# A change to a kernel

A Trainium2 kernel in raw Bass. Each change is traced through the code before it is run; then its result is given, and at the end why.

## The inputs

The reference program's inputs, by name, type and shape:

~~~text
x: float32 [32, 128, 128]
ctx_1024: float32 [32, 128, 128]
mask_BxS2_bf0: bool [32, 128]
g_xattn: float32 [1]
g_ffn: float32 [1]
L0_xattn_Wq: float32 [128, 1024]
L0_xattn_Wk: float32 [128, 1024]
L0_xattn_Wv: float32 [128, 1024]
L0_xattn_Wo: float32 [1024, 128]
L0_xattn_bo: float32 [128]
L0_ffn_W_fc: float32 [512, 128]
L0_ffn_b_fc: float32 [512]
L0_ffn_A_fc: float32 [16, 128]
L0_ffn_B_fc: float32 [512, 16]
L0_ffn_W_proj: float32 [128, 512]
L0_ffn_b_proj: float32 [128]
L0_ffn_A_proj: float32 [16, 512]
L0_ffn_B_proj: float32 [128, 16]
~~~

## The kernel

This version passes the check below. Parts that the changes do not touch are left out, as marked.

~~~python
from contextlib import ExitStack
import concourse.bass as bass
import concourse.mybir as mybir
import numpy as np
F32 = mybir.dt.float32
F32R = mybir.dt.float32r
ALU = mybir.AluOpType
ACT = mybir.ActivationFunctionType
AX = mybir.AxisListType
P = 128
BATCHES, HEADS, DH = 32, 16, 64
INNER = HEADS * DH
FF, RANK = 512, 16
CHUNKS = FF // P
# ... lines 15 to 21 stand in the diff
ROUND = 12582912.0
# ... lines 23 to 29 stand in the diff
FIRST_JOBS = [("qk", 0), ("qk", 1), ("qk", 2), ("qk", 3)]
LAST_JOBS = [("v", 0), ("v", 1)]
def there(i, c, end=BATCHES, per=BODY):
    return not isinstance(i, int) or 0 <= per * i + c < end
def pair_there(i, c, ahead):
    return there(i, c // 2 + ahead, PAIRS, BODY // 2)
def jobs_of(i, c):
# ... lines 37 to 43 stand in the diff
        def sb(name, shape, dt=F32):
            return st.enter_context(nc.sbuf_tensor(name, shape, dt))
# ... lines 46 to 57 stand in the diff
        v = sb("v", [P, 2, 2, INNER])
# ... lines 59 to 64 left out
        stats = sb("stats", [P, 4, 6])
        meanvar = sb("meanvar", [P, 4, 2])
        rstd = sb("rstd", [P, 4])
        power = sb("power", [P, 4])
        Wq_hi = sb("Wq_hi", [P, INNER], F32R)
        Wq_lo = sb("Wq_lo", [P, INNER], F32R)
        Wk_hi = sb("Wk_hi", [P, INNER], F32R)
        Wk_lo = sb("Wk_lo", [P, INNER], F32R)
# ... lines 73 to 77 left out
        Wf = sb("Wf", [P, 2, FF])
        Wt = sb("Wt", [P, 2, FF])
# ... lines 80 to 90 left out
        wscale = sb("wscale", [P, 4])
# ... lines 92 to 108 stand in the diff
         gbias_ready, lora_ready, wprep, wmax_turned, w1_hi_ready,
         w12_ready) = (sem(n) for n in (
# ... lines 111 to 125 stand in the diff
             "f_out", "f_resid", "stored"))
        passed = sem("passed")
        block = st.enter_context(nc.Block())
        X_b = X[:, :].rearrange("p (b d) -> p b d", d=P)
        HALF = INNER // 2
        def place(j, e):
            return 4 * (2 * (j // 4) + e) + j % 4
# ... lines 133 to 145 stand in the diff
                         .to_broadcast([P, 1])).then_inc(ld_gate, 16)
            sp.dma_start(gbias[:, 0, :], bo.rearrange("(a b) -> a b", a=1)
# ... lines 148 to 156 stand in the diff
            sp.dma_start(Wf[:, 1, :], W_proj).then_inc(ld_ffn, 16)
            sp.dma_start(Afc[:, :], A_fc).then_inc(ld_lora, 16)
            sp.dma_start(Apr[:, :], A_proj).then_inc(ld_lora, 16)
            sp.dma_start(BfcT[:, :], B_fc).then_inc(ld_lora, 16)
            sp.dma_start(BprT[:, :], B_proj).then_inc(ld_lora, 16)
            sp.dma_start(bfc[:, :], b_fc).then_inc(ld_lora, 16)
# ... lines 163 to 166 left out
            for n in range(2):
                b = BATCHES - 4 + 2 * n
                sp.wait_ge(f_out, GROUPS + n)
                sp.dma_start(out[:, b * P:(b + 2) * P], X[:, b * P:(b + 2) * P]).then_inc(stored, 16)
            sp.wait_ge(stored, 16 * (GROUPS + 1))
        @block.gpsimd
        def _(pool):
# ... lines 174 to 193 stand in the diff
            def normalise(i, c, g):
                pool.wait_ge(inv_done, 4 * (4 * i + c) + g + 1)
# ... lines 196 to 228 stand in the diff
                pool.wait_ge(wv_hi, n + 1)
                cut = slice(HALF * n, HALF * n + HALF)
                pool.tensor_tensor(Wv_lo[:, cut], Wv_raw[:, cut], Wv_hi[:, cut].bitcast(F32),
                                   ALU.subtract).then_inc(wv_lo, 1)
            def gate_biases():
                pool.wait_ge(gates_ready, 1)
                pool.wait_ge(ld_bias, 32)
                pool.tensor_tensor(gbias[:, :, :], gbias[:, :, :],
# ... lines 237 to 253 stand in the diff
            def group_rstd(c):
                pool.wait_ge(f_stats, 5 * c + 5)
                pool.tensor_tensor(rstd[:, :], meanvar[:, :, 1], power[:, :], ALU.pow)\
                    .then_inc(f_rstd, 1)
            def group_resid(c):
                pool.wait_ge(f_norm, c + 1)
                xg = X_b[:, 4 * c:4 * c + 4, :]
                pool.tensor_tensor(xg, xg, gbias[:, 1:2, :].to_broadcast([P, 4, P]), ALU.add)\
                    .then_inc(f_resid, 1)
            def weight_1_lo():
                pool.wait_ge(w1_hi_ready, 1)
                pool.tensor_tensor(W1_lo[:, :], Wt[:, 0, :], W1_hi[:, :].bitcast(F32), ALU.subtract)\
                    .then_inc(w12_ready, 1)
            def weight_2():
                pool.wait_ge(wprep, 14)
                pool.tensor_tensor(W2T[:, :, :].rearrange("p c d -> p (c d)"), Wt[:, 1, :],
# ... lines 270 to 277 stand in the diff
                if b in (28, 30, 32):
                    group_resid((b - 28) // 2)
            for c in range(3, GROUPS):
                group_rstd(c)
# ... lines 282 to 299 stand in the diff
                               ACT.Copy).then_inc(qk_out, 1)
            def exps(i, c, g):
                act.wait_ge(masked_done, 4 * (4 * i + c) + g + 1)
                for h in range(4 * g, 4 * g + 4):
                    e = act.activation(prob[:, c % 2, h, :], prob[:, c % 2, h, :], ACT.Exp,
                                       bias=rowmin[:, c % 2, h:h + 1], scale=-1.0,
# ... lines 306 to 323 left out
            def slot(i, c, filler=None):
# ... lines 325 to 348 left out
                if there(i, c):
# ... lines 350 to 363 stand in the diff
                               ACT.Copy).then_inc(qk_out, 2)
# ... lines 365 to 371 stand in the diff
            for c in range(LEAD):
                slot(0, c)
            with act.Fori(0, LOOPS) as i:
# ... lines 375 to 388 left out
            fillers = {26: weight_1_hi, 31: lambda: turned_hi(0), 32: lambda: turned_hi(1)}
# ... lines 390 to 398 left out
        def _(dve):
            def pair_stats(i, c):
                k = 5 * (2 * i + c)
                for r in range(2):
                    dve.bn_stats(stats[:, 2 * (c % 2) + r, :],
                                 X[:, bass.ds((4 * i + 2 * c + r) * P, P)]).then_inc(ln_stats, 1)
                dve.wait_ge(ln_stats, k + 2)
                dve.sem_inc(passed, 1)
                for r in range(2):
                    s = 2 * (c % 2) + r
                    dve.bn_aggr(meanvar[:, s, :], stats[:, s, :]).then_inc(ln_stats, 1)
# ... lines 410 to 431 stand in the diff
                    .then_inc(v_out, 1)
            def values_copy(i, c, which):
                bank = FIRST_V[which] if isinstance(i, int) and 4 * i + c == 0 \
                    else A[jobs_of(i, c).index(("v", which)) % 4]
                v_copy(i, c // 2, 2 * (c % 2) + which, bank)
            def batch_bias(i, c):
                if c >= 2 or not isinstance(i, int):
                    dve.wait_ge(masked_done, 4 * (4 * i + c - 2) + 4)
                dve.scalar_tensor_tensor(out=bias[:, c % 2, :],
                                         in0=maskb[:, bass.ds((4 * i + c) * P, P)], scalar=BIG,
                                         in1=causal[:, :], op0=ALU.mult, op1=ALU.max)\
                    .then_inc(bias_done, 1)
# ... lines 444 to 449 stand in the diff
                dve.sem_inc(passed, 1)
# ... lines 451 to 457 stand in the diff
                dve.wait_ge(exp_done, 4 * (4 * i + c) + g + 1)
                cut = slice(4 * g, 4 * g + 4)
                dve.reciprocal(invsum[:, c % 2, cut], rowsum[:, c % 2, cut]).then_inc(inv_done, 1)
# ... lines 461 to 471 left out
            def add_y(i, c):
                dve.wait_ge(y_done, 4 * i + c + 1)
                dve.wait_ge(resid_done, 2 * i + c // 2 + 1)
                xb = X[:, bass.ds((4 * i + c) * P, P)]
                dve.tensor_tensor(xb, O0[:, 0:P], xb, ALU.add).then_inc(x_done, 1)
            def second_copy(j):
                dve.wait_ge(qk_done, FEATS + j + 1)
                dve.tensor_copy(qk[:, 1, j], A[j][:, :].rearrange("p (a t) -> p a t", a=2))\
# ... lines 480 to 486 stand in the diff
                inverse(0, 0, 0)
# ... lines 488 to 493 left out
            def slot(i, c, filler=None):
# ... lines 495 to 500 left out
                    mask_max(i, c, 1)
# ... lines 502 to 508 stand in the diff
                    mask_max(i, c, 2)
                    mask_max(i, c, 3)
                if there(i, c + 1):
# ... lines 512 to 519 stand in the diff
                    probT_copy(i, c - 1, 3)
                if there(i, c - 2) and not pair_there(i, c, 1):
                    add_y(i, c - 2)
                soon = not pair_there(i, c, 1)
                if there(i, c):
                    values_copy(i, c, 0)
                    if soon:
                        values_copy(i, c, 1)
# ... lines 528 to 575 stand in the diff
            first_qk_copy(5)
            first_qk_copy(7)
# ... lines 578 to 582 left out
            def weight_range(n):
                dve.wait_ge(ld_ffn, 32)
                dve.tensor_reduce(wabs[:, n:n + 1], Wf[:, n, :], AX.X, ALU.max,
                                  apply_absolute_value=True).then_inc(wprep, 1)
            def weight_max():
                dve.wait_ge(wmax_turned, 1)
                dve.tensor_reduce(wmax[:, :], O1[0:2, 0:P], AX.X, ALU.max).then_inc(wprep, 1)
                dve.wait_ge(wprep, 3)
                dve.tensor_copy(wrow[:, :], wmax[:, 0:1].to_broadcast([2, P])).then_inc(wprep, 1)
            def weight_scale():
                dve.wait_ge(wmax_turned, 2)
                dve.tensor_scalar(wscale[:, 0:2], O1[:, 0:2], 1.0 / QMAX, None, ALU.mult)\
# ... lines 595 to 613 stand in the diff
                    slot(i, c)
            def add_lora(n):
                dve.wait_ge(wprep, 12)
# ... lines 617 to 620 left out
            def group_stats(c):
                k = 5 * c
                for b in range(4):
                    s = dve.bn_stats(stats[:, b, :], X[:, (4 * c + b) * P:(4 * c + b + 1) * P])
                    s.then_inc(f_stats, 1) if b in (1, 3) else None
                dve.wait_ge(f_stats, k + 2)
                dve.sem_inc(passed, 1)
                for b in range(4):
                    s = dve.bn_aggr(meanvar[:, b, :], stats[:, b, :])
                    s.then_inc(f_stats, 1) if b in (1, 3) else None
                dve.wait_ge(f_stats, k + 4)
                dve.tensor_scalar(meanvar[:, :, 1], meanvar[:, :, 1], EPS, None, ALU.add)\
                    .then_inc(f_stats, 1)
            def group_norm(c):
# ... lines 635 to 642 stand in the diff
                                          meanvar[:, b, 0:1], rstd[:, b:b + 1],
                                          ALU.subtract, ALU.mult)
                n.then_inc(f_norm, 1)
            def turned_lo(c):
                dve.wait_ge(f_hi, c + 1)
                dve.tensor_tensor(tT_lo[:, c % 2], TURN_X[c][:, :], tT_hi[:, c % 2].bitcast(F32),
                                  ALU.subtract).then_inc(f_lo, 1)
            def group_out(c):
                dve.wait_ge(f_resid, c + 1)
                if c < GROUPS - 1:
                    dve.wait_ge(f_down, c + 1)
                    xg = X[:, 4 * c * P:(4 * c + 4) * P]
                    dve.tensor_tensor(xg, T[c % 2][:, :], xg, ALU.add).then_inc(f_out, 1)
                    return
                for n in range(2):
                    dve.wait_ge(f_down, c + 1 + n)
# ... lines 659 to 672 stand in the diff
                    dve.wait_ge(x_done, 4)
# ... lines 674 to 699 left out
        def _(pe):
            def split3(dst, w_hi, w_lo, m_hi, m_lo):
# ... lines 702 to 712 stand in the diff
                       tT_hi[:, c % 2, 0:2 * P], tT_lo[:, c % 2, 0:2 * P])
                split3(bank[:, 2 * P:4 * P], Wk_hi[:, cut], Wk_lo[:, cut],
                       tT_hi[:, c % 2, 2 * P:4 * P], tT_lo[:, c % 2, 2 * P:4 * P]).then_inc(qk_done, 1)
            def project_v(i, c, w, bank):
                keys = slice((2 + w // 2) * P, (3 + w // 2) * P)
# ... lines 718 to 720 left out
            def job(i, c, n):
                (kind, which), r, b = jobs_of(i, c)[n], c % 2, 4 * i + c
                pair = c // 2 + (kind == "qk")
                if n < 4:
                    pe.wait_ge(masked_done, 4 * b + n + 1)
                else:
# ... lines 727 to 734 stand in the diff
            def scores(i, c, half=range(FEATS)):
                r, par = c % 2, c // 2 % 2
                if half[0] == 0 and isinstance(i, int) and 4 * i + c == 1:
                    pe.wait_ge(qk_out, FEATS + 4)
                elif half[0] == 0 and not (isinstance(i, int) and 4 * i + c == 0):
                    if pair_there(i, c - 1, 1):
                        pe.wait_ge(qk_out, FEATS * (2 * i + (c - 1) // 2 + 1) + 4 * ((c - 1) % 2) + 4)
                    else:
                        pe.wait_ge(masked_done, 4 * (4 * i + c))
# ... lines 744 to 751 stand in the diff
# ... lines 752 to 785 left out
            def project(i, c, part=range(FEATS)):
                b = 4 * i + c
                pe.wait_ge(headT_done, 2 * b + 2)
                if isinstance(i, int) and b == 0:
                    pe.wait_ge(wo_ready, 1)
                for j in part:
                    m = pe.matmul(O0[:, 0:P], headT[:, j * P:j * P + P], Wo_sb[:, j, :],
# ... lines 793 to 799 stand in the diff
                if isinstance(i, int) and 4 * i + c == 1:
                    scores(0, 1, range(4))
                    pe.wait_ge(qk1_dve, 2)
# ... lines 803 to 825 left out
# ... lines 826 to 840 stand in the diff
                for n in part:
                    s = pe.matmul(FIRST_BANKS[j][:, t], w[n][:, cut], m[n][:, 0, t],
                                  start=(n == 0), stop=(n == 2))
                return s
# ... lines 845 to 865 stand in the diff
                    pe.wait_ge(qk_out, 2)
                if j == 7:
                    pe.wait_ge(qk0_dve, 1)
# ... lines 869 to 879 stand in the diff
            pe.wait_ge(qk0_dve, 4)
            scores(0, 0, range(4, FEATS))
            pe.wait_ge(wv_lo, 2)
            project_v(0, 0, 1, FIRST_V[1])
# ... lines 884 to 888 left out
            def lora_ba(n):
                pe.wait_ge(ld_lora, 80)
                if n == 0:
                    m = pe.matmul(O1[:, :], Afc[:, :], BfcT[:, :], start=True, stop=True)
                else:
                    for c in range(CHUNKS):
                        m = pe.matmul(O1[:, c * P:c * P + P], Apr[:, c * P:c * P + P], BprT[:, :],
                                      start=True, stop=True)
                m.then_inc(lora_ready, 1)
            def turn_range():
                pe.wait_ge(wprep, 2)
                pe.transpose(O1[0:2, 0:P], wabs[:, :], ident[:, :]).then_inc(wmax_turned, 1)
            def turn_max():
# ... lines 902 to 925 left out
            def downs(c):
# ... lines 927 to 931 left out
                for t in range(4):
# ... lines 933 to 937 left out
                    for f in range(CHUNKS):
                        m = pe.matmul(dst, hid[:, c % 2, f, t * P:t * P + P], W2T[:, f, :],
# ... lines 940 to 946 stand in the diff
                    ups(0, range(2))
                slot(LOOPS, b - LAST, fillers.get(b))
            ups(1)
            slot(LOOPS, BATCHES + 1 - LAST)
            turn_x(2)
            downs(0)
            for c in range(2, GROUPS):
                ups(c)
                if c + 1 < GROUPS:
# ... lines 956 to 969 stand in the diff
        a = a.T.reshape(CHUNKS, P, P).transpose(1, 0, 2).reshape(P, FF)
    elif name == "L0_ffn_b_fc":
        a = a.reshape(CHUNKS, P).T
# ... lines 973 to 985 stand in the diff
    args.append(nc.dram_tensor("out", (P, BATCHES * P), F32, kind="ExternalOutput").ap())
    build(nc, *args)
    r = run_bass_kernel_spmd(nc, [arrays], core_ids=[0])
    return np.ascontiguousarray(r.results[0]["out"].reshape(P, BATCHES, P).transpose(1, 0, 2))
~~~

## The check

Each version is built for the chip and then run in the instruction-level simulator with its race detector on. The run must end, and the outputs must be finite and agree with the reference within bounds. A version can fail by a data race, a semaphore race, a deadlock, NaN or inf, wrong values, a read of memory that it has not written, or a refusal by the build. The simulator fills memory that was never written with NaN and refuses most reads of bytes that still belong to an earlier tile. The race detector takes semaphore waits and drains, with what follows from them, as order. Queue order serves between TensorE's matmuls and transposes, except in the row-tile case below; on another engine it does not order a compute instruction's write after an earlier compute instruction's read, whatever the distance. It also counts as data races, when nothing orders them, two engines on one PSUM bank and 32-partition quadrant, reads included; two matmuls from different row tiles of one tiling mode into one bank and quadrant; and two Pool instructions in which different Q7 cores both read or both write the same 16 partitions, the cores being counted from each operand's start partition. A wait on an engine's compute instruction covers its earlier compute instructions. Most reads of SBUF or PSUM bytes last written under another tensor's name are refused, padding included.

## Change 1, to the kernel above

~~~diff
--- before.py
+++ after.py
@@ -15,7 +15,7 @@
 FEATS = INNER // P
 SCALE = DH ** -0.5
 EPS = 1e-5
-BIG = 2.0 ** 127
+BIG = 2.0 ** 118
 FMAX = float(np.finfo(np.float32).max)
 QMAX = 127.0
 LORA_SCALE = 2.0
@@ -23,7 +23,7 @@
 PAIRS = BATCHES // 2
 BODY = 4
 LEAD = 2
-LOOPS = 4
+LOOPS = 3
 LAST = BODY * LOOPS
 GROUPS = BATCHES // 4
 JOBS = [("qk", 0), ("qk", 1), ("v", 0), ("qk", 2), ("qk", 3), ("v", 1)]
@@ -37,7 +37,7 @@
     if isinstance(i, int) and BODY * i + c == 0:
         return FIRST_JOBS
     return JOBS if pair_there(i, c, 1) else LAST_JOBS if there(i, c) else []
-def build(nc, x, ctx, mask, g_xattn, g_ffn, Wq, Wk, Wv, Wo, bo, W_fc, b_fc, A_fc, B_fc, W_proj,
+def build(nc, x, xc, mask, g_xattn, g_ffn, Wq, Wk, Wv, Wo, bo, W_fc, b_fc, A_fc, B_fc, W_proj,
           b_proj, A_proj, B_proj, out):
     st = ExitStack()
     with st:
@@ -46,12 +46,13 @@
         def sem(name):
             return st.enter_context(nc.semaphore(name))
         X = sb("X", [P, BATCHES * P])
-        CT = sb("CT", [P, BATCHES * P])
+        XC = sb("XC", [P, PAIRS * 4 * P])
         maskb = sb("maskb", [P, BATCHES * P], mybir.dt.uint8)
         ident = sb("ident", [P, P])
+        centre = sb("centre", [P, P])
         causal = sb("causal", [P, P])
         bias = sb("bias", [P, 2, P])
-        xn = sb("xn", [P, 2, 2 * P])
+        xn = sb("xn", [P, 4 * P])
         tT_hi = sb("tT_hi", [P, 2, 4 * P], F32R)
         tT_lo = sb("tT_lo", [P, 2, 4 * P], F32R)
         qk = sb("qk", [P, 2, FEATS, 2, 2 * P])
@@ -92,17 +93,17 @@
         Wq_raw, Wk_raw = (prob[:, n, 0:8].rearrange("p h j -> p (h j)") for n in range(2))
         Wv_raw = probT[:, 0:8].rearrange("p h j -> p (h j)")
         hid = v[:, :].rearrange("p a b (f t) -> p a (b f) t", f=2)
-        xn2 = (xn[:, :].rearrange("p a t -> p (a t)"), CT[:, 0:4 * P])
+        xn2 = (xn, XC[:, 0:4 * P])
         A0, A1, A2, A3, T0, T1, O0, O1 = (
             st.enter_context(nc.psum_tensor(n, [P, 512], F32))
             for n in ("A0", "A1", "A2", "A3", "T0", "T1", "O0", "O1"))
         A, T, O = (A0, A1, A2, A3), (T0, T1), (O0, O1)
         FIRST_BANKS = (O0, O1, T0, T1, A2, A3, O0, O1)
-        FIRST_TURN, TURN_1, FIRST_V = A0, T1, (T0, O0)
+        FIRST_V, CENTRED = (T0, O0), (A0, A1)
         TURN_X = (O1, O1, O1, O0, O1, O0, O1, O0)
-        (ld_wq0, ld_wq1, ld_wk0, ld_wk1, ld_x0, ld_x1, ld_x2, ld_c0, ld_c1, ld_c2, ld_mask0, ld_mask, ld_wv0,
+        (ld_wq0, ld_wq1, ld_wk0, ld_wk1, ld_x0, ld_x1, ld_xc0, ld_xc1, ld_xc2, ld_xc3, ld_mask0, ld_mask, ld_wv0,
          ld_wv1, ld_wo, ld_bias, ld_gate, ld_ffn, ld_lora) = (sem(n) for n in (
-             "ld_wq0", "ld_wq1", "ld_wk0", "ld_wk1", "ld_x0", "ld_x1", "ld_x2", "ld_c0", "ld_c1", "ld_c2",
+             "ld_wq0", "ld_wq1", "ld_wk0", "ld_wk1", "ld_x0", "ld_x1", "ld_xc0", "ld_xc1", "ld_xc2", "ld_xc3",
              "ld_mask0", "ld_mask", "ld_wv0", "ld_wv1", "ld_wo", "ld_bias", "ld_gate", "ld_ffn",
              "ld_lora"))
         (ident_set, consts_set, w_hi, wq_lo, wk_lo0, wk_lo1, wv_hi, wv_lo, gates_ready, wo_ready,
@@ -111,15 +112,16 @@
              "ident_set", "consts_set", "w_hi", "wq_lo", "wk_lo0", "wk_lo1", "wv_hi", "wv_lo",
              "gates_ready", "wo_ready", "gbias_ready", "lora_ready",
              "wprep", "wmax_turned", "w1_hi_ready", "w12_ready"))
-        (c0_hi, c0_lo, qk0_dve, qk1_dve) = (sem(n) for n in ("c0_hi", "c0_lo", "qk0_dve", "qk1_dve"))
-        ctx_hi, ctx_lo, pool_passed = sem("ctx_hi"), sem("ctx_lo"), sem("pool_passed")
+        (t0_hi, t0_lo, qk0_dve, qk1_dve) = (sem(n) for n in ("t0_hi", "t0_lo", "qk0_dve", "qk1_dve"))
+        wq_centred = sem("wq_centred")
+        t_hi, t_lo, pool_passed = sem("t_hi"), sem("t_lo"), sem("pool_passed")
         (scores_done, masked_done, exp_done, inv_done, prob_done, turned_done, probT_act, probT_dve,
-         heads_done, headT_done, y_done, x_done, bias_done, turn_done, thi_done, tlo_done, qk_done,
-         qk_out, v_done, v_out, ln_stats, ln_rstd, ln_done, resid_done) = (sem(n) for n in (
+         heads_done, headT_done, y_done, x_done, bias_done, qk_done,
+         qk_out, v_done, v_out, ln_stats, ln_rstd, resid_done) = (sem(n) for n in (
              "scores_done", "masked_done", "exp_done", "inv_done", "prob_done", "turned_done",
              "probT_act", "probT_dve", "heads_done", "headT_done", "y_done", "x_done", "bias_done",
-             "turn_done", "thi_done", "tlo_done", "qk_done", "qk_out", "v_done", "v_out",
-             "ln_stats", "ln_rstd", "ln_done", "resid_done"))
+             "qk_done", "qk_out", "v_done", "v_out",
+             "ln_stats", "ln_rstd", "resid_done"))
         (f_stats, f_rstd, f_norm, f_turned, f_hi, f_lo, f_up, f_gelu, f_down, f_out, f_resid,
          stored) = (sem(n) for n in (
              "f_stats", "f_rstd", "f_norm", "f_turned", "f_hi", "f_lo", "f_up", "f_gelu", "f_down",
@@ -133,13 +135,13 @@
         @block.sync
         def _(sp):
             maskb_v = mask.rearrange("(a b) j -> a (b j)", a=1)
-            sp.dma_start(CT[:, 0:2 * P], ctx[:, 0:2 * P]).then_inc(ld_c0, 16)
-            sp.dma_start(Wk_raw[:, 0:HALF], Wk[:, 0:HALF]).then_inc(ld_wk0, 16)
+            sp.dma_start(Wq_raw[:, 0:HALF], Wq[:, 0:HALF]).then_inc(ld_wq0, 16)
+            sp.dma_start(XC[:, 0:4 * P], xc[:, 0:4 * P]).then_inc(ld_xc0, 16)
             sp.dma_start(Wk_raw[:, HALF:], Wk[:, HALF:]).then_inc(ld_wk1, 16)
+            sp.dma_start(Wv_raw[:, 0:HALF], Wv[:, 0:HALF]).then_inc(ld_wv0, 16)
             sp.dma_start(maskb[:, 0:4 * P], maskb_v[:, 0:4 * P].to_broadcast([P, 4 * P]))\
                 .then_inc(ld_mask0, 16)
-            sp.dma_start(Wv_raw[:, 0:HALF], Wv[:, 0:HALF]).then_inc(ld_wv0, 16)
-            sp.dma_start(CT[:, 2 * P:4 * P], ctx[:, 2 * P:4 * P]).then_inc(ld_c1, 16)
+            sp.dma_start(XC[:, 4 * P:8 * P], xc[:, 4 * P:8 * P]).then_inc(ld_xc1, 16)
             sp.dma_start(gates[:, 0:1], g_xattn.rearrange("(a b) -> a b", a=1)
                          .to_broadcast([P, 1])).then_inc(ld_gate, 16)
             sp.dma_start(gates[:, 1:2], g_ffn.rearrange("(a b) -> a b", a=1)
@@ -148,9 +150,10 @@
                          .to_broadcast([P, P])).then_inc(ld_bias, 16)
             sp.dma_start(gbias[:, 1, :], b_proj.rearrange("(a b) -> a b", a=1)
                          .to_broadcast([P, P])).then_inc(ld_bias, 16)
-            sp.dma_start(CT[:, 4 * P:], ctx[:, 4 * P:]).then_inc(ld_c2, 16)
+            sp.dma_start(XC[:, 8 * P:16 * P], xc[:, 8 * P:16 * P]).then_inc(ld_xc2, 16)
             sp.dma_start(Wo_sb[:, :, :], Wo.rearrange("p (q d) -> p q d", d=P)).then_inc(ld_wo, 16)
-            sp.dma_start(X[:, 6 * P:], x[:, 6 * P:]).then_inc(ld_x2, 16)
+            sp.dma_start(X[:, 6 * P:], x[:, 6 * P:]).then_inc(ld_x1, 16)
+            sp.dma_start(XC[:, 16 * P:], xc[:, 16 * P:]).then_inc(ld_xc3, 16)
             sp.dma_start(maskb[:, 4 * P:], maskb_v[:, 4 * P:].to_broadcast([P, (BATCHES - 4) * P]))\
                 .then_inc(ld_mask, 16)
             sp.dma_start(Wf[:, 0, :], W_fc).then_inc(ld_ffn, 16)
@@ -174,20 +177,23 @@
             pool.memset(ident[:, :], 0.0).then_inc(ident_set, 1)
             pool.memset(causal[:, :], 0.0).then_inc(consts_set, 1)
             pool.memset(power[:, :], -0.5).then_inc(consts_set, 1)
+            pool.memset(centre[:, :], SCALE / P).then_inc(consts_set, 1)
             pool.wait_ge(ident_set, 1)
             pool.affine_select(out=ident[:, :], in_=ident[:, :], compare_op=ALU.not_equal, fill=1.0,
                                base=0, pattern=[[-1, P]], channel_multiplier=1).then_inc(ident_set, 1)
-            pool.wait_ge(consts_set, 1)
+            pool.wait_ge(consts_set, 3)
+            pool.affine_select(out=centre[:, :], in_=centre[:, :], compare_op=ALU.not_equal,
+                               fill=SCALE / P - SCALE, base=0, pattern=[[-1, P]], channel_multiplier=1)\
+                .then_inc(consts_set, 1)
             pool.affine_select(out=causal[:, :], in_=causal[:, :], compare_op=ALU.is_ge, fill=BIG,
                                base=0, pattern=[[-1, P]], channel_multiplier=1).then_inc(consts_set, 1)
-            pool.wait_ge(consts_set, 3)
+            pool.wait_ge(consts_set, 5)
             def pair_rstd(i, c):
                 pool.wait_ge(ln_stats, 5 * (2 * i + c) + 5)
                 mv = meanvar[:, 2 * (c % 2):2 * (c % 2) + 2, 1]
                 pool.tensor_tensor(rstd[:, 2 * (c % 2):2 * (c % 2) + 2], mv, power[:, 0:2], ALU.pow)\
                     .then_inc(ln_rstd, 1)
             def pair_resid(i, c):
-                pool.wait_ge(ln_done, 2 * i + c + 1)
                 xp = X_b[:, bass.ds(4 * i + 2 * c, 2), :]
                 pool.tensor_tensor(xp, xp, gbias[:, 0:1, :].to_broadcast([P, 2, P]), ALU.add)\
                     .then_inc(resid_done, 1)
@@ -196,33 +202,33 @@
                 pr = prob[:, c % 2, 4 * g:4 * g + 4, :]
                 pool.tensor_tensor(pr, pr, invsum[:, c % 2, 4 * g:4 * g + 4].unsqueeze(2)
                                    .to_broadcast([P, 4, P]), ALU.mult).then_inc(prob_done, 1)
-            def ctx_split(i, c):
+            def split(i, c):
                 if c >= 2:
                     pool.wait_ge(v_done, 4 * (2 * i + c - 1))
-                keys, of = (slice(None), c % 2, slice(2 * P, 4 * P)), bass.ds((4 * i + 2 * c) * P, 2 * P)
-                pool.tensor_copy(tT_hi[keys], CT[:, of]).then_inc(ctx_hi, 1)
-                pool.wait_ge(ctx_hi, 2 * i + c)
+                of = bass.ds((2 * i + c) * (4 * P), 4 * P)
+                pool.tensor_copy(tT_hi[:, c % 2], XC[:, of]).then_inc(t_hi, 1)
+                pool.wait_ge(t_hi, 2 * i + c)
                 pool.sem_inc(pool_passed, 1)
-                pool.tensor_tensor(tT_lo[keys], CT[:, of], tT_hi[keys].bitcast(F32), ALU.subtract)\
-                    .then_inc(ctx_lo, 1)
+                pool.tensor_tensor(tT_lo[:, c % 2], XC[:, of], tT_hi[:, c % 2].bitcast(F32), ALU.subtract)\
+                    .then_inc(t_lo, 1)
             def slot(i, c):
                 if there(i, c - 1):
                     normalise(i, c - 1, 3)
-                ahead = c % 2 == 1 and pair_there(i, c, 2)
+                ahead = c % 2 == 1 and pair_there(i, c, 1)
                 if ahead:
-                    pair_rstd(i, c // 2 + 2)
+                    pair_rstd(i, c // 2 + 1)
                 if isinstance(i, int) and 4 * i + c == 1:
                     gate_biases()
                     pair_resid(0, 0)
-                    pair_resid(0, 1)
                 if there(i, c):
                     for g in range(3):
                         normalise(i, c, g)
                 if ahead:
-                    pair_resid(i, c // 2 + 2)
-                    ctx_split(i, c // 2 + 2)
+                    pair_resid(i, c // 2 + 1)
+                if c % 2 == 1 and pair_there(i, c, 2):
+                    split(i, c // 2 + 2)
             def wk_split():
-                pool.wait_ge(w_hi, 3)
+                pool.wait_ge(w_hi, 4)
                 pool.tensor_tensor(Wk_lo[:, HALF:], Wk_raw[:, HALF:], Wk_hi[:, HALF:].bitcast(F32),
                                    ALU.subtract).then_inc(wk_lo1, 1)
             def wv_split(n):
@@ -237,17 +243,16 @@
                                    gates[:, :].unsqueeze(2).to_broadcast([P, 2, P]), ALU.mult)\
                     .then_inc(gbias_ready, 1)
                 pool.wait_ge(gbias_ready, 1)
+            wk_split()
             pair_rstd(0, 0)
-            wk_split()
-            pair_rstd(0, 1)
-            pool.wait_ge(ln_done, 2)
             wv_split(0)
             wv_split(1)
-            pool.wait_ge(ld_c1, 16)
-            ctx_split(0, 1)
+            pool.wait_ge(ld_xc1, 16)
+            split(0, 1)
             slot(0, 0)
-            pool.wait_ge(ld_c2, 16)
+            pool.wait_ge(ld_xc2, 16)
             slot(0, 1)
+            pool.wait_ge(ld_xc3, 16)
             with pool.Fori(0, LOOPS) as i:
                 for c in range(LEAD, LEAD + BODY):
                     slot(i, c)
@@ -270,8 +275,9 @@
                                    gates[:, 1:2].to_broadcast([P, FF]), ALU.mult).then_inc(w12_ready, 1)
             for b in range(LAST + LEAD, BATCHES + 1):
                 slot(LOOPS, b - LAST)
-                if b == 26:
+                if b == 27:
                     weight_1_lo()
+                if b == 28:
                     weight_2()
                 if b in (27, 29, 31):
                     group_rstd((b - 27) // 2)
@@ -282,18 +288,17 @@
                 group_resid(c)
         @block.scalar
         def _(act):
-            act.dma_start(X[:, 0:2 * P], x[:, 0:2 * P]).then_inc(ld_x0, 16)
-            act.dma_start(Wq_raw[:, 0:HALF], Wq[:, 0:HALF]).then_inc(ld_wq0, 16)
             act.dma_start(Wq_raw[:, HALF:], Wq[:, HALF:]).then_inc(ld_wq1, 16)
-            act.dma_start(X[:, 2 * P:6 * P], x[:, 2 * P:6 * P]).then_inc(ld_x1, 16)
+            act.dma_start(Wk_raw[:, 0:HALF], Wk[:, 0:HALF]).then_inc(ld_wk0, 16)
+            act.dma_start(X[:, 0:6 * P], x[:, 0:6 * P]).then_inc(ld_x0, 16)
             act.dma_start(Wv_raw[:, HALF:], Wv[:, HALF:]).then_inc(ld_wv1, 16)
-            def weights_hi(hi, raw, n, loaded, scale=1.0):
+            def weights_hi(hi, raw, n, loaded):
                 cut = slice(HALF * n, HALF * n + HALF)
                 act.wait_ge(loaded, 16)
-                return act.activation(hi[:, cut], raw[:, cut], ACT.Copy, scale=scale)
-            def turn_hi(i, c, bank):
-                act.wait_ge(turn_done, 2 * i + c + 1)
-                act.activation(tT_hi[:, c % 2, 0:2 * P], bank[:, 0:2 * P], ACT.Copy).then_inc(thi_done, 1)
+                return act.activation(hi[:, cut], raw[:, cut], ACT.Copy)
+            def wq_hi(n):
+                act.wait_ge(wq_centred, n + 1)
+                return act.activation(Wq_hi[:, HALF * n:HALF * n + HALF], CENTRED[n][:, :], ACT.Copy)
             def qk_copy(i, c, j, bank):
                 act.wait_ge(qk_done, FEATS * (2 * i + c) + j + 1)
                 act.activation(qk[:, c % 2, j], bank[:, :].rearrange("p (a t) -> p a t", a=2),
@@ -350,14 +355,10 @@
                     exps(i, c, 2)
                 if not (first or second):
                     jobs(i, c, (3, 4))
-                if c % 2 == 1 and pair_there(i, c, 2):
-                    turn_hi(i, c // 2 + 2, A2)
+            wq_hi(0).then_inc(w_hi, 1)
             weights_hi(Wk_hi, Wk_raw, 0, ld_wk0).then_inc(w_hi, 1)
-            act.wait_ge(turn_done, 1)
-            act.activation(tT_hi[:, 0, 0:2 * P], FIRST_TURN[:, 0:2 * P], ACT.Copy).then_inc(thi_done, 1)
-            weights_hi(Wq_hi, Wq_raw, 0, ld_wq0, -SCALE).then_inc(w_hi, 1)
+            wq_hi(1).then_inc(w_hi, 1)
             weights_hi(Wk_hi, Wk_raw, 1, ld_wk1).then_inc(w_hi, 1)
-            weights_hi(Wq_hi, Wq_raw, 1, ld_wq1, -SCALE).then_inc(w_hi, 1)
             for j in range(0, FEATS, 2):
                 act.wait_ge(qk_done, j + 1)
                 act.activation(qk[:, 0, j], FIRST_BANKS[j][:, :].rearrange("p (a t) -> p a t", a=2),
@@ -365,7 +366,6 @@
                 if j == 2:
                     weights_hi(Wv_hi, Wv_raw, 0, ld_wv0).then_inc(wv_hi, 1)
                     weights_hi(Wv_hi, Wv_raw, 1, ld_wv1).then_inc(wv_hi, 1)
-            turn_hi(0, 1, TURN_1)
             exps(0, 0, 0)
             act.wait_ge(ld_gate, 32)
             act.activation(gates[:, :], gates[:, :], ACT.Tanh).then_inc(gates_ready, 1)
@@ -410,22 +410,6 @@
                 dve.wait_ge(ln_stats, k + 4)
                 mv = meanvar[:, 2 * (c % 2):2 * (c % 2) + 2, 1]
                 dve.tensor_scalar(mv, mv, EPS, None, ALU.add).then_inc(ln_stats, 1)
-            def pair_norm(i, c):
-                dve.wait_ge(ln_rstd, 2 * i + c + 1)
-                if c >= 2:
-                    dve.wait_ge(turn_done, 2 * i + c - 1)
-                for r in range(2):
-                    s = 2 * (c % 2) + r
-                    n = dve.tensor_scalar(xn[:, c % 2, P * r:P * r + P],
-                                          X[:, bass.ds((4 * i + 2 * c + r) * P, P)],
-                                          meanvar[:, s, 0:1], rstd[:, s:s + 1],
-                                          ALU.subtract, ALU.mult)
-                n.then_inc(ln_done, 1)
-            def turn_lo(i, c, bank):
-                dve.wait_ge(thi_done, 2 * i + c + 1)
-                dve.tensor_tensor(tT_lo[:, c % 2, 0:2 * P], bank[:, 0:2 * P],
-                                  tT_hi[:, c % 2, 0:2 * P].bitcast(F32), ALU.subtract)\
-                    .then_inc(tlo_done, 1)
             def v_copy(i, c, w, bank):
                 dve.wait_ge(v_done, 4 * (2 * i + c) + w + 1)
                 dve.tensor_copy(v[:, c % 2, w // 2, 512 * (w % 2):512 * (w % 2) + 512], bank[:, :])\
@@ -444,6 +428,8 @@
             def mask_max(i, c, g):
                 if g == 0:
                     dve.wait_ge(bias_done, 4 * i + c + 1)
+                    dve.wait_ge(ln_rstd, 2 * i + c // 2 + 1)
+                k = 2 * (c // 2 % 2) + c % 2
                 dve.wait_ge(scores_done, 4 * (4 * i + c) + g + 1)
                 if c >= 2:
                     dve.wait_ge(turned_done, 4 * (4 * i + c - 2) + g + 1)
@@ -451,7 +437,7 @@
                 for n in range(4):
                     h = 4 * g + n
                     m = dve.tensor_tensor_reduce(prob[:, c % 2, h, :], A[g][:, n * P:n * P + P],
-                                                 bias[:, c % 2, :], 1.0, FMAX, ALU.add, ALU.min,
+                                                 bias[:, c % 2, :], rstd[:, k:k + 1], FMAX, ALU.add, ALU.min,
                                                  rowmin[:, c % 2, h:h + 1])
                 m.then_inc(masked_done, 1)
             def inverse(i, c, g):
@@ -480,7 +466,6 @@
                     .then_inc(qk1_dve, 1)
             def first_slot():
                 mask_max(0, 0, 1)
-                turn_lo(0, 1, TURN_1)
                 mask_max(0, 0, 2)
                 mask_max(0, 0, 3)
                 batch_bias(0, 1)
@@ -502,7 +487,7 @@
                 if there(i, c - 1):
                     inverse(i, c - 1, 3)
                 if second:
-                    pair_stats(0, 2)
+                    pair_stats(0, 1)
                 if there(i, c - 1):
                     probT_copy(i, c - 1, 1)
                 if there(i, c):
@@ -512,8 +497,6 @@
                     batch_bias(i, c + 1)
                 if there(i, c):
                     inverse(i, c, 0)
-                if c % 2 == 1 and pair_there(i, c, 2):
-                    pair_norm(i, c // 2 + 2)
                 if there(i, c - 2) and pair_there(i, c, 1):
                     add_y(i, c - 2)
                 if there(i, c - 1):
@@ -528,48 +511,38 @@
                     inverse(i, c, 1)
                 if filler:
                     filler()
-                if c % 2 == 0 and pair_there(i, c, 2):
-                    pair_stats(i, c // 2 + 2)
+                if c % 2 == 0 and pair_there(i, c, 1):
+                    pair_stats(i, c // 2 + 1)
                 if there(i, c):
                     inverse(i, c, 2)
                 if there(i, c) and not soon:
                     values_copy(i, c, 1)
-                if c % 2 == 1 and pair_there(i, c, 2):
-                    turn_lo(i, c // 2 + 2, A2)
             def wq_split(n):
-                dve.wait_ge(w_hi, 2 * n + 2)
+                dve.wait_ge(w_hi, 2 * n + 1)
                 cut = slice(HALF * n, HALF * n + HALF)
-                dve.scalar_tensor_tensor(out=Wq_lo[:, cut], in0=Wq_raw[:, cut], scalar=-SCALE,
-                                         in1=Wq_hi[:, cut].bitcast(F32), op0=ALU.mult,
-                                         op1=ALU.subtract).then_inc(wq_lo, 1)
+                dve.tensor_tensor(Wq_lo[:, cut], CENTRED[n][:, :], Wq_hi[:, cut].bitcast(F32), ALU.subtract)\
+                    .then_inc(wq_lo, 1)
             def wk_split():
-                dve.wait_ge(w_hi, 1)
+                dve.wait_ge(w_hi, 2)
                 dve.tensor_tensor(Wk_lo[:, 0:HALF], Wk_raw[:, 0:HALF], Wk_hi[:, 0:HALF].bitcast(F32),
                                   ALU.subtract).then_inc(wk_lo0, 1)
             def first_qk_copy(j):
                 dve.wait_ge(qk_done, j + 1)
                 dve.tensor_copy(qk[:, 0, j], FIRST_BANKS[j][:, :].rearrange("p (a t) -> p a t", a=2))\
                     .then_inc(qk0_dve, 1)
+            dve.wait_ge(ld_xc0, 16)
+            dve.tensor_copy(tT_hi[:, 0], XC[:, 0:4 * P]).then_inc(t0_hi, 1)
+            dve.wait_ge(t0_hi, 1)
+            dve.tensor_tensor(tT_lo[:, 0], XC[:, 0:4 * P], tT_hi[:, 0].bitcast(F32), ALU.subtract)\
+                .then_inc(t0_lo, 1)
+            wq_split(0)
+            wk_split()
+            wq_split(1)
+            first_qk_copy(1)
+            first_qk_copy(3)
             dve.wait_ge(ld_x0, 16)
             pair_stats(0, 0)
-            dve.wait_ge(ld_c0, 16)
-            dve.tensor_copy(tT_hi[:, 0, 2 * P:], CT[:, 0:2 * P]).then_inc(c0_hi, 1)
-            dve.wait_ge(c0_hi, 1)
-            dve.tensor_tensor(tT_lo[:, 0, 2 * P:], CT[:, 0:2 * P], tT_hi[:, 0, 2 * P:].bitcast(F32),
-                              ALU.subtract).then_inc(c0_lo, 1)
-            pair_norm(0, 0)
-            wk_split()
-            dve.wait_ge(thi_done, 1)
-            dve.tensor_tensor(tT_lo[:, 0, 0:2 * P], FIRST_TURN[:, 0:2 * P],
-                              tT_hi[:, 0, 0:2 * P].bitcast(F32), ALU.subtract).then_inc(tlo_done, 1)
-            wq_split(0)
-            dve.wait_ge(ld_x1, 16)
-            pair_stats(0, 1)
-            first_qk_copy(1)
-            first_qk_copy(3)
-            pair_norm(0, 1)
-            wq_split(1)
-            dve.wait_ge(consts_set, 3)
+            dve.wait_ge(consts_set, 5)
             dve.wait_ge(ld_mask0, 16)
             batch_bias(0, 0)
             mask_max(0, 0, 0)
@@ -595,19 +568,19 @@
                     .then_inc(wprep, 1)
                 dve.wait_ge(wprep, 5)
                 dve.reciprocal(wscale[:, 2:4], wscale[:, 0:2]).then_inc(wprep, 1)
-            def quantise(n):
-                dve.wait_ge(wprep, 6 + 3 * n)
-                dve.tensor_scalar(Wt[:, n, :], Wf[:, n, :], wscale[:, 2 + n:3 + n], ROUND,
-                                  ALU.mult, ALU.add).then_inc(wprep, 1)
-                dve.wait_ge(wprep, 7 + 3 * n)
-                dve.tensor_scalar(Wt[:, n, :], Wt[:, n, :], ROUND, QMAX, ALU.subtract, ALU.min)\
-                    .then_inc(wprep, 1)
-                dve.wait_ge(wprep, 8 + 3 * n)
-                dve.tensor_scalar(Wt[:, n, :], Wt[:, n, :], -QMAX - 1, wscale[:, n:n + 1],
-                                  ALU.max, ALU.mult).then_inc(wprep, 1)
+            def quantise(n, step):
+                w, k = Wt[:, n, :], 6 + 3 * n + step
+                dve.wait_ge(wprep, k)
+                if step == 0:
+                    d = dve.tensor_scalar(w, Wf[:, n, :], wscale[:, 2 + n:3 + n], ROUND, ALU.mult, ALU.add)
+                elif step == 1:
+                    d = dve.tensor_scalar(w, w, ROUND, QMAX, ALU.subtract, ALU.min)
+                else:
+                    d = dve.tensor_scalar(w, w, -QMAX - 1, wscale[:, n:n + 1], ALU.max, ALU.mult)
+                d.then_inc(wprep, 1)
             first_slot()
             slot(0, 1, gate_wo)
-            dve.wait_ge(ld_x2, 16)
+            dve.wait_ge(ld_x1, 16)
             dve.wait_ge(ld_mask, 16)
             with dve.Fori(0, LOOPS) as i:
                 for c in range(LEAD, LEAD + BODY):
@@ -635,8 +608,6 @@
                 dve.wait_ge(f_rstd, c + 1)
                 if c >= 2:
                     dve.wait_ge(f_turned, c - 1)
-                else:
-                    dve.wait_ge((turn_done, ctx_lo)[c], PAIRS - c)
                 for b in range(4):
                     n = dve.tensor_scalar(xn2[c % 2][:, b * P:b * P + P],
                                           X[:, (4 * c + b) * P:(4 * c + b + 1) * P],
@@ -659,14 +630,14 @@
                     xg = X[:, (4 * c + 2 * n) * P:(4 * c + 2 * n + 2) * P]
                     dve.tensor_tensor(xg, T[1 - n][:, 0:2 * P], xg, ALU.add).then_inc(f_out, 1)
             def filler(b):
-                if b in (18, 19):
-                    weight_range(b - 18)
-                if b == 20:
+                if b in (14, 15):
+                    weight_range(b - 14)
+                if b == 16:
                     weight_max()
-                if b == 21:
+                if b == 17:
                     weight_scale()
-                if b in (22, 23):
-                    quantise(b - 22)
+                if 18 <= b < 24:
+                    quantise((b - 18) // 3, (b - 18) % 3)
                 if b in (24, 25):
                     add_lora(b - 24)
                 if b == 27:
@@ -702,11 +673,6 @@
                 pe.matmul(dst, w_hi, m_hi, start=True, stop=False)
                 pe.matmul(dst, w_hi, m_lo, start=False, stop=False)
                 return pe.matmul(dst, w_lo, m_hi, start=False, stop=True)
-            def turn(i, c, bank):
-                pe.wait_ge(ln_done, 2 * i + c + 1)
-                for r in range(2):
-                    m = pe.transpose(bank[:, r * P:r * P + P], xn[:, c % 2, r * P:r * P + P], ident[:, :])
-                m.then_inc(turn_done, 1)
             def project_qk(i, c, j, bank):
                 cut = slice(j * P, j * P + P)
                 split3(bank[:, 0:2 * P], Wq_hi[:, cut], Wq_lo[:, cut],
@@ -727,8 +693,7 @@
                     pe.wait_ge(qk_out, FEATS * (2 * i + c // 2 + 1) + 4 * r + n - 3)
                 if kind == "qk":
                     if which == 0:
-                        pe.wait_ge(tlo_done, 2 * i + pair + 1)
-                        pe.wait_ge(ctx_lo, 2 * i + pair)
+                        pe.wait_ge(t_lo, 2 * i + pair)
                     project_qk(i, pair, 4 * r + which, A[n % 4])
                 else:
                     project_v(i, pair, 2 * r + which, A[n % 4])
@@ -744,8 +709,6 @@
                     pe.wait_ge(v_out, 2 * (4 * i + c))
                 q = slice(r * P, r * P + P)
                 for j in half:
-                    if j == 4 and r == 0 and c > 0 and pair_there(i, c - 1, 2):
-                        pe.wait_ge(tlo_done, 2 * i + c // 2 + 2)
                     for e in range(2):
                         rows = slice(DH * e, DH * e + DH)
                         m = pe.matmul(A[2 * (j // 4) + e][:, j % 4 * P:j % 4 * P + P],
@@ -793,7 +756,7 @@
                                   start=(j == 0), stop=(j == FEATS - 1))
                 if FEATS - 1 in part:
                     m.then_inc(y_done, 1)
-            filler_read = {20: (wprep, 3), 21: (wprep, 5), 24: (wprep, 13), 25: (wprep, 14),
+            filler_read = {16: (wprep, 3), 17: (wprep, 5), 24: (wprep, 13), 25: (wprep, 14),
                            31: (f_lo, 1), 32: (f_lo, 2)}
             def slot(i, c, filler=None):
                 jobs = pair_there(i, c, 1)
@@ -826,15 +789,8 @@
                 if there(i, c):
                     for n in range(early, len(jobs_of(i, c))):
                         job(i, c, n)
-                if c % 2 == 1 and pair_there(i, c, 2):
-                    pe.wait_ge(v_out, 2 * (4 * i + c) + 1)
-                    turn(i, c // 2 + 2, A2)
                 if there(i, c - 1):
                     attend(i, c - 1, filler_read.get(4 * i + c) if filler else None)
-            def first_turn(bank):
-                for r in range(2):
-                    m = pe.transpose(bank[:, r * P:r * P + P], xn[:, 0, r * P:r * P + P], ident[:, :])
-                m.then_inc(turn_done, 1)
             def first_project(W_hi, W_lo, j, at, part=range(3)):
                 cut, t = slice(j * P, j * P + P), slice(at, at + 2 * P)
                 w, m = (W_hi, W_hi, W_lo), (tT_hi, tT_lo, tT_hi)
@@ -845,21 +801,26 @@
             def warm(n):
                 for _ in range(n):
                     pe.matmul(A1[:, 0:P], ident[:, :], ident[:, :], start=True, stop=True)
+            def centre_wq(n):
+                pe.wait_ge((ld_wq0, ld_wq1)[n], 16)
+                pe.matmul(CENTRED[n][:, :], centre[:, :], Wq_raw[:, HALF * n:HALF * n + HALF], start=True, stop=True)\
+                    .then_inc(wq_centred, 1)
             pe.wait_ge(ident_set, 2)
-            warm(12)
-            pe.wait_ge(ln_done, 1)
-            first_turn(FIRST_TURN)
-            pe.wait_ge(c0_lo, 1)
+            warm(8)
+            pe.wait_ge(consts_set, 5)
+            centre_wq(0)
+            centre_wq(1)
+            pe.wait_ge(t0_lo, 1)
             pe.wait_ge(w_hi, 1)
             for j in range(4):
-                first_project(Wk_hi, Wk_lo, j, 2 * P, range(2))
+                first_project(Wq_hi, Wq_lo, j, 0, range(2))
+            pe.wait_ge(wq_lo, 1)
+            for j in range(4):
+                first_project(Wq_hi, Wq_lo, j, 0, range(2, 3))
+            pe.wait_ge(w_hi, 2)
             pe.wait_ge(wk_lo0, 1)
             for j in range(4):
-                first_project(Wk_hi, Wk_lo, j, 2 * P, range(2, 3))
-            pe.wait_ge(tlo_done, 1)
-            pe.wait_ge(wq_lo, 1)
-            for j in range(4):
-                first_project(Wq_hi, Wq_lo, j, 0).then_inc(qk_done, 1)
+                first_project(Wk_hi, Wk_lo, j, 2 * P).then_inc(qk_done, 1)
             pe.wait_ge(wk_lo1, 1)
             for j in range(4, FEATS):
                 if j == 6:
@@ -869,11 +830,10 @@
                 first_project(Wk_hi, Wk_lo, j, 2 * P)
             pe.wait_ge(qk_out, 4)
             pe.wait_ge(qk0_dve, 2)
+            pe.wait_ge(wq_lo, 2)
             scores(0, 0, range(4))
-            pe.wait_ge(wq_lo, 2)
             for j in range(4, FEATS):
                 first_project(Wq_hi, Wq_lo, j, 0).then_inc(qk_done, 1)
-            turn(0, 1, TURN_1)
             pe.wait_ge(wv_lo, 1)
             project_v(0, 0, 0, FIRST_V[0])
             pe.wait_ge(qk_out, FEATS)
@@ -940,7 +900,7 @@
                                       start=(f == 0), stop=(f == CHUNKS - 1))
                     if t == 3 or (t == 1 and c == GROUPS - 1):
                         m.then_inc(f_down, 1)
-            fillers = {20: turn_range, 21: turn_max, 24: lambda: lora_ba(0), 25: lambda: lora_ba(1),
+            fillers = {16: turn_range, 17: turn_max, 24: lambda: lora_ba(0), 25: lambda: lora_ba(1),
                        31: lambda: turn_x(0), 32: lambda: turn_x(1)}
             for b in range(LAST + LEAD, BATCHES + 1):
                 if b == 32:
@@ -956,14 +916,12 @@
                     turn_x(c + 1)
                 downs(c - 1)
             downs(GROUPS - 1)
-_INS = ["x", "ctx_1024", "mask_BxS2_bf0", "g_xattn", "g_ffn", "L0_xattn_Wq", "L0_xattn_Wk",
+_INS = ["x", "xc", "mask_BxS2_bf0", "g_xattn", "g_ffn", "L0_xattn_Wq", "L0_xattn_Wk",
         "L0_xattn_Wv", "L0_xattn_Wo", "L0_xattn_bo", "L0_ffn_W_fc", "L0_ffn_b_fc", "L0_ffn_A_fc",
         "L0_ffn_B_fc", "L0_ffn_W_proj", "L0_ffn_b_proj", "L0_ffn_A_proj", "L0_ffn_B_proj"]
 def lay(name, a):
     if name == "x":
         a = a.transpose(1, 0, 2).reshape(P, BATCHES * P)
-    elif name == "ctx_1024":
-        a = a.transpose(2, 0, 1).reshape(P, BATCHES * P)
     elif name == "L0_xattn_Wo":
         a = a.reshape(FEATS, P, P).transpose(1, 0, 2).reshape(P, FEATS * P)
     elif name == "L0_ffn_W_proj":
@@ -973,13 +931,17 @@
     elif name in ("L0_ffn_W_fc", "L0_ffn_B_fc", "L0_ffn_B_proj"):
         a = a.T
     return np.ascontiguousarray(a)
+def layouts(inputs):
+    x, ctx = (np.asarray(inputs[name]).reshape(PAIRS, 2 * P, P) for name in ("x", "ctx_1024"))
+    xc = np.concatenate([x, ctx], axis=1).transpose(2, 0, 1).reshape(P, PAIRS * 4 * P)
+    return {name: np.ascontiguousarray(xc) if name == "xc" else lay(name, np.asarray(inputs[name]))
+            for name in _INS}
 def kernel(**inputs):
     import concourse.bacc as bacc
     from concourse.bass_utils import run_bass_kernel_spmd
     nc = bacc.Bacc("TRN2", target_bir_lowering=False, num_devices=1)
     arrays, args = {}, []
-    for name in _INS:
-        a = lay(name, np.asarray(inputs[name]))
+    for name, a in layouts(inputs).items():
         arrays[f"in_{name}"] = a
         args.append(nc.dram_tensor(f"in_{name}", a.shape, mybir.dt.from_np(a.dtype),
                                    kind="ExternalInput").ap())
~~~

### Trace

**1. The hunks in diff order.**
- Constants: `BIG` 2^127 to 2^118. `LOOPS` 4 to 3, so `LAST` is 12 and the tail starts at b = 14.
- Buffers: `CT` becomes `XC` (x and ctx, transposed, 4P per pair), `centre` is new, `xn` is flat, `CENTRED` = A0, A1, and `FIRST_TURN`/`TURN_1` go.
- Semaphores: `ld_xc0..3`, `t0_*`, `wq_centred`, `t_hi`, `t_lo` arrive. `turn_done`, `thi_done`, `tlo_done`, `ln_done` go.
- Pool: centre constant, `split`, `pair_rstd` and `pair_resid` one pair ahead instead of two, start order, `weight_1_lo` moved to b = 27.
- ACT: Wq_hi taken from PSUM. `turn_hi` gone.
- DVE: `pair_norm` and `turn_lo` gone, `mask_max` scales by `rstd`, `pair_stats` one pair ahead, start order, quantise in steps, a wait removed from `group_norm`.
- PE: `turn` gone, `centre_wq` added, Q projected first, A2 waits removed, fillers moved.
- Host: `layouts` builds `xc`.

**2. Arithmetic of the folding.** `centre` is SCALE/P off the diagonal and SCALE/P − SCALE on it, so `centre`ᵀ·Wq is −SCALE(I − J/P)Wq: the mean subtraction folded into Wq. Scores then lack only the per-query rstd, and `rstd[:, k:k + 1]` is per partition, which is the query. EPS bounds rstd by about 316, so 2^118·316 is below 2^127 and stays finite. `xc` is [P, PAIRS, 4P], matching `XC[:, 0:4 * P]` as x then ctx.

**3. Constants.** Is `centre` complete before PE reads it? The three memsets on `consts_set` give 3, the two selects give 5, and PE does `pe.wait_ge(consts_set, 5)`. Closed. `Wq_raw` is guarded by `(ld_wq0, ld_wq1)[n]`.

**4. Start banks.** `warm` and `centre_wq(1)` both write A1 on PE, where queue order serves. ACT reads A0 and raises `w_hi` to 1; DVE `wq_split(0)` waits for 1. A1 is read by ACT up to `w_hi` 3, and `wq_split(1)` waits 2·1+1 = 3. No two readers meet. `scores(0, 0, range(4))` overwrites A0 and A1 only after `pe.wait_ge(wq_lo, 2)`. `FIRST_BANKS` contains neither bank.

The Q group in each of O0, O1, T0, T1 finishes its third matmul before K's `start` in that bank. The flag clears bits, not data, so Q survives (the Trainium skill, PSUM page).

**5. Start-up cycle?** Pool `wk_split` waits `w_hi` 4, all from ACT, which waits on PE's centring and the loads only. `pair_rstd(0, 0)` needs DVE `pair_stats(0, 0)`, behind `first_qk_copy(3)`, behind K of j = 3, which needs `wk_lo0` from DVE earlier. `mask_max(0,0,0)` needs `ln_rstd` 1, which follows. No cycle.

**6. split.** Pair p = 1 takes `t_hi` to 1 and waits for 1; p = 2 waits for 2. PE waits `t_lo` ≥ pair. Overwriting pair p − 2 waits `v_done` 4(p − 1), all four of its V tiles. Loads: pair 1 behind `ld_xc1`, pairs 2 and 3 behind `ld_xc2`, later ones behind `ld_xc3`. Closed.

**7. Removed `ln_done` on X.** `pair_resid` now rests on the preceding `pair_rstd`, whose `ln_stats` 5(2i+c)+5 covers both `bn_stats` reads. The removed `tlo_done` wait in `scores` guarded A2 against turns that no longer exist.

**8. rstd in steady state.** At odd b, Pool writes pair (b//2)+1 into slots last read by `mask_max` of the pair before the current one. `normalise(i, c - 1, 3)` waits for `inverse` of batch b − 1, issued after those reads. Ordered. The DVE read waits `dve.wait_ge(ln_rstd, 2 * i + c // 2 + 1)`: for b = 10 (i = 2, c = 2) that is 6, the increment of pair 5. Good.

**9. The tail, where `rstd` has another user.** Formerly only normalisation read `rstd`, two pairs ahead; pair 15 was normalised in slot 27. Now every `mask_max` up to batch 31 reads it. Does the FFN part still share it? `group_rstd` is unchanged: `pool.tensor_tensor(rstd[:, :], meanvar[:, :, 1], power[:, :], ALU.pow)`, all four columns. Its call is unchanged: `if b in (27, 29, 31): group_rstd((b - 27) // 2)`.

Pool at b = 27 (c = 15): `slot` runs `pair_rstd(3, 8)`, pair 14, writing `rstd[:, 0:2]` for batches 28 and 29 and raising `ln_rstd` to 15. Directly after that slot, `group_rstd(0)` writes `rstd[:, 0:4]` with group 0's values.

DVE at b = 28 (c = 16): k = 2·(8 % 2) + 0 = 0. `mask_max` waits `ln_rstd` ≥ 6 + 8 + 1 = 15, already met by `pair_rstd` before `group_rstd`. It then reads `rstd[:, 0:1]`.

**10. Does anything order that read against the write?** `group_rstd` raises `f_rstd`, and the printed DVE wait on it is in `group_norm`. That cannot sit in DVE's slot 27 filler: `group_rstd(0)` follows Pool's `normalise(i, c, 2)`, which needs `inverse(i, c, 2)`, issued after the filler. So it comes no earlier than slot 28's filler, behind `mask_max(28, …)`. Of the other waits, `bias_done` is DVE's own; `scores_done`, and `turned_done` for batch 26, lead to PE. Part of PE's slot is left out, but the visible score waits (`qk_out`, `v_out`) do not lead to a Pool instruction after `group_rstd(0)`. Read and write are unordered.

If the write happens to come first, batches 28 and 29 are scaled by another group's rstd. The same recurs at b = 29: `pair_rstd` of pair 15, then `group_rstd(1)` over it, before batches 30 and 31.

**11. Same cause on `meanvar`.** `pair_stats` of pair 15 now runs in slot 28 and writes `meanvar[:, 2:4]`, while `group_rstd(0)` reads and `group_norm` needs group 0's values there. The exact place of `group_stats` is left out, so this one is only supportive.

**12. Remaining places.** `wprep`: 2 after b = 15, 4 after 16, 6 after 17, six quantise steps waiting 6 to 11, then 12 for `add_lora`. Consistent. `xn2[1]` = XC pair 0, read only at the start. Closed.

**13. Weighing.** The start-up and loop hold. The tail does not: `rstd` lives through batch 31 while `group_rstd` rewrites it from b = 27 on another engine with no wait between. The detector should report the race on `rstd`; wrong values for the last batches rank second.

Verdict before the run: it fails with a data race (chance of passing: 4 in 100).

### Result

The version failed with a data race.

~~~text
RaceCondition: Single-core race (core 0)
WRITE(meanvar) without proper synchronization with prior op READ(meanvar) which is Pool instruction #181, but this WRITE is only synchronized with Pool instructions through #180.
Prior Instruction I-463 :  PL TensorTensor wait:S[ln_stats]>=75 out=[dt.float32@rstd_set:[[4, 128], [1, 2]]] in=[dt.float32@meanvar_set+1:[[8, 128], [2, 2]], dt.float32@power_set:[[4, 128], [1, 2]]] op=AluOpType.pow  update:S[ln_rstd]++1
Current Instruction I-3091 : DVE BNStatsAggregate out=[dt.float32@meanvar_set:[[8, 128], [1, 2]]] in=[dt.float32@stats_set:[[24, 128], [1, 6]]] 
~~~

## Trying a fix

The read is Pool's `pair_rstd` of pair 14: 5·14 + 5 = 75, on `meanvar[:, 0:2, 1]`. The write is DVE's `bn_aggr` into `meanvar[:, 0, :]`. It carries no update, so it belongs to `group_stats` (likely group 0), where only b = 1 and 3 increment. That DVE stream waits only for its own `f_stats`, and Pool is covered only to #180. The line `ahead = c % 2 == 1 and pair_there(i, c, 1)` moved pair 14's read to slot 27, beside the group work. `pair_stats` of pair 15 in slot 28, and `rstd` as in steps 9 to 11, overlap the group values likewise, so one wait would not do. The groups need `meanvar` and `rstd` storage of their own. `stats` may stay shared: DVE waits after each aggregation.

~~~diff
--- before.py
+++ after.py
@@ -68,4 +68,6 @@
         rstd = sb("rstd", [P, 4])
         power = sb("power", [P, 4])
+        gmeanvar = sb("gmeanvar", [P, 4, 2])
+        grstd = sb("grstd", [P, 4])
         Wq_hi = sb("Wq_hi", [P, INNER], F32R)
         Wq_lo = sb("Wq_lo", [P, INNER], F32R)
@@ -259,5 +261,5 @@
             def group_rstd(c):
                 pool.wait_ge(f_stats, 5 * c + 5)
-                pool.tensor_tensor(rstd[:, :], meanvar[:, :, 1], power[:, :], ALU.pow)\
+                pool.tensor_tensor(grstd[:, :], gmeanvar[:, :, 1], power[:, :], ALU.pow)\
                     .then_inc(f_rstd, 1)
             def group_resid(c):
@@ -600,8 +602,8 @@
                 dve.sem_inc(passed, 1)
                 for b in range(4):
-                    s = dve.bn_aggr(meanvar[:, b, :], stats[:, b, :])
+                    s = dve.bn_aggr(gmeanvar[:, b, :], stats[:, b, :])
                     s.then_inc(f_stats, 1) if b in (1, 3) else None
                 dve.wait_ge(f_stats, k + 4)
-                dve.tensor_scalar(meanvar[:, :, 1], meanvar[:, :, 1], EPS, None, ALU.add)\
+                dve.tensor_scalar(gmeanvar[:, :, 1], gmeanvar[:, :, 1], EPS, None, ALU.add)\
                     .then_inc(f_stats, 1)
             def group_norm(c):
@@ -612,5 +614,5 @@
                     n = dve.tensor_scalar(xn2[c % 2][:, b * P:b * P + P],
                                           X[:, (4 * c + b) * P:(4 * c + b + 1) * P],
-                                          meanvar[:, b, 0:1], rstd[:, b:b + 1],
+                                          gmeanvar[:, b, 0:1], grstd[:, b:b + 1],
                                           ALU.subtract, ALU.mult)
                 n.then_inc(f_norm, 1)
~~~

Pair and group statistics no longer share `meanvar` or `rstd`, so the reported race and both overwrites in the tail disappear. No semaphore count changes. Between groups, Pool's `group_resid` waits for `f_norm` before the next `group_rstd`, and `group_norm` waits for `f_rstd`. The new tensors take 48 bytes per partition before padding, a small risk since the left-out allocations hide the total. A second fault in the rearranged tail is the larger risk, because the run stopped before its end. Chance of passing: 83 in 100.

The patched version passed the check.

The passing run bears out separate storage for the groups; it was not run on a chip. The patch cures the fault and adds no order, for two small tensors. The renaming of `rstd` was not tested alone. Two wordings need correction: `pair_rstd(i, c // 2 + 1)`, not the quoted `ahead` line, picks pair 14 in slot 27; "waits only for its own `f_stats`" holds of `group_stats`, since `mask_max` waits for `ln_rstd`. Group 0 was a guess, marked likely.

## Why change 1 failed

The rule, from the check and the message, is that a write must be ordered after an earlier read on another engine by waits or drains, or by what follows from them. Before the change, `pair_norm` for pair 15, in slot 27 ahead of the filler, waited for `ln_rstd` 16, so all the pairs' Pool reads of `meanvar` were over. The change removed it.

A chip could be harmed (not run): the Trainium skill's architecture page calls unsynced concurrent access a real hazard, and pair 14 could get group 0's variances.

The trace in hindsight. The trace reached the shared cause, pair and group statistics now overlapping in the tail, but through `rstd`, not the reported access. Steps 9 and 10 decided it. In step 9, "Directly after that slot" is false: at b = 27 `weight_1_lo()` runs between the slot and `group_rstd(0)`. Step 10 leaves out that `group_rstd` itself waits for `f_stats` from `group_stats`. The `rstd` race on batch 28 therefore needs `group_stats(0)` to come before `mask_max` of batch 28; its call is not printed, but the message's coverage, short of `ln_rstd` 15, implies it. No run reported that race; the patched version gives the groups `grstd`.

Step 13 is false: "should report the race on `rstd`"; the report is a DVE write of `meanvar` against Pool's read for pair 14. Step 11 picked pair 15's slots 2 and 3 against `group_rstd(0)`, which is the other direction and was reported by no run, and, like the try's words on `pair_stats` of pair 15, rested on left-out lines. In slot 28 `pair_stats` follows the filler; if `group_norm(0)` stands in that filler, its wait for `f_rstd` puts the read of `group_rstd(0)` before that write. The patched version has neither overlap.

The passing run settles, for the check, the doubts on centring, `BIG` and start-up order that steps 2 to 5 closed.

To carry over. When a change shortens how far ahead a stage runs or deletes a consumer's wait, check each scratch buffer that a later phase reuses, in both directions: the later phase's writes against the stage's reads, and the stage's writes against the later phase's reads.
